# A change to a kernel

A Trainium2 kernel in Tile. Each change is traced through the code before it is run; then its result is given, and at the end why.

## The kernel

This version passes the check below. Lines that stand in the diff are not repeated here, as marked.

~~~python
from contextlib import ExitStack
import concourse.bass as bass
import concourse.tile as tile
from concourse import mybir
from concourse.masks import make_identity
from concourse._compat import with_exitstack
F32 = mybir.dt.float32
F32R = mybir.dt.float32r
BF16 = mybir.dt.bfloat16
AF = mybir.ActivationFunctionType
ALU = mybir.AluOpType
AX = mybir.AxisListType
# ... lines 13 to 50 stand in the diff
    dve.tensor_copy(identb, ident)
# ... lines 52 to 69 stand in the diff
        sp.dma_start(raw[:, 0:full, :], w[0:128 * full].rearrange("(k p) c -> p k c", p=128))
        if rows % 128:
            sp.dma_start(raw[0:rows % 128, full, :], w[128 * full:rows])
        hi = cp.tile([128, nk, C], F32R, name=nm + "h")
        lo = cp.tile([128, nk, C], F32R, name=nm + "l")
        for (p, k0, k1) in ((128, 0, full), (rows % 128, full, full + 1)):
            if p and k1 > k0:
# ... lines 77 to 415 stand in the diff
    ctx_ = np.asarray(inputs["ctx_2048"])
    NB = x.shape[0]
    g = lambda n: np.asarray(inputs["L0_xattn_" + n])
    text = ctx_[:, 0:TT]
    ip = ctx_[:, TT:].reshape(NB * NI, E)
    cT = np.concatenate([text, text[:, 0:TP - TT]], axis=1).transpose(0, 2, 1)
    perm = []
    for m0, nh in ((0, 8), (8, 8), (16, 4)):
        perm += [(m0 + j) * DH + d for d in range(DH) for j in range(nh)]
    perm = np.array(perm)
    sel = np.zeros((NB * NI, NB * 80), np.float32)
    for b in range(NB):
        for h in range(H):
            for n in range(NI):
                sel[NI * b + n, 80 * b + NI * h + n] = 1.0
    msk = np.zeros((80, C), np.float32)
    for h in range(H):
        msk[NI * h:NI * h + NI, DH * h:DH * h + DH] = 1.0
    arrays = {
        "x": x, "xT": x.reshape(NB * S, C).T, "cT": cT, "ipT": ip.T, "ipN": ip,
        "fs": np.asarray(inputs["fside_S_0"]).reshape(S, 1),
        "wq": g("W_q")[:, perm], "wk": g("W_k")[:, perm], "wv": g("W_v"),
        "wki": g("W_k_ip")[:, perm], "wvi": g("W_v_ip"), "wo": g("W_out"),
        "bo": g("b_out").reshape(1, C), "sel": sel, "msk": msk,
    }
    return {k: np.ascontiguousarray(v) for k, v in arrays.items()}
def kernel(**inputs):
    import concourse.bacc as _bacc
    from concourse.bass_utils import run_bass_kernel_spmd as _run
    nc = _bacc.Bacc("TRN2", target_bir_lowering=False, num_devices=1)
    arrays = _layout(inputs)
    args = [nc.dram_tensor(f"in_{n}", a.shape, mybir.dt.from_np(a.dtype), kind="ExternalInput").ap()
            for n, a in arrays.items()]
    out = nc.dram_tensor("out_0", arrays["x"].shape, F32, kind="ExternalOutput").ap()
    with tile.TileContext(nc) as tc:
        xattn_kernel(tc, *args, out)
    r = _run(nc, [{f"in_{n}": a for n, a in arrays.items()}], core_ids=[0])
    return r.results[0]["out_0"]
~~~

## The check

Each version is built for the chip and then run in the instruction-level simulator with its race detector on. The run must end, and the outputs must be finite and agree with the reference within bounds. A version can fail by a data race, a semaphore race, a deadlock, NaN or inf, wrong values, a read of memory that it has not written, or a refusal by the build. The simulator fills memory that was never written with NaN and refuses most reads of bytes that still belong to an earlier tile. Tile gives a tile its slot at its first write; tiles of one tag take their slots in the order in which the code first writes them, while other ready work may be reordered; a deadlock over slots is found when the kernel is built. The race detector takes semaphore waits and drains, with what follows from them, as order. Queue order serves between TensorE's matmuls and transposes, except in the row-tile case below; on another engine it does not order a compute instruction's write after an earlier compute instruction's read, whatever the distance. It also counts as data races, when nothing orders them, two engines on one PSUM bank and 32-partition quadrant, reads included; two matmuls from different row tiles of one tiling mode into one bank and quadrant; and two Pool instructions in which different Q7 cores both read or both write the same 16 partitions, the cores being counted from each operand's start partition. A wait on an engine's compute instruction covers its earlier compute instructions. Most reads of SBUF or PSUM bytes last written under another tensor's name are refused, padding included.

## Change 1, to the kernel above

~~~diff
--- before.py
+++ after.py
@@ -13,38 +13,87 @@
 PSUM = bass.MemoryType.PSUM
 S, C, E, H, DH = 112, 320, 512, 20, 16
 TT, NI = 371, 4
-TP = 384
+TP = TT + 1
 XW = NI + TP
 EK = E // 128
 CK = ((0, 128), (1, 128), (2, 64))
-TK = ((0, 128), (1, 128), (2, 115))
-UB = 276
-UW = 944
-ZW = DH + NI + TT + 1
+T0 = (0, 116, 244)
+TN = (116, 128, 127)
+TE = (116, 244, 372)
+US = 264
+UO = DH + NI
+UW = 2 * US + UO + TE[2]
+MC = 4
 LEAD = 10
+STEP = 980.0
 EPS = 1e-12
+DBG = True
 @with_exitstack
 def xattn_kernel(ctx: ExitStack, tc: tile.TileContext, x, xT, cT, ipT, ipN, fs,
                  wq, wk, wv, wki, wvi, wo, bo, sel, msk, out):
     nc = tc.nc
-    ctx.enter_context(tc.manual_schedule())
     NB = x.shape[0]
+    NH = NB * H
     NTOK = ipN.shape[0]
     pe, act, dve, pool, sp = nc.tensor, nc.scalar, nc.vector, nc.gpsimd, nc.sync
+    ctx.enter_context(tc.manual_schedule())
     cp = ctx.enter_context(tc.tile_pool(name="cp", bufs=1))
+    p1 = ctx.enter_context(tc.tile_pool(name="p1", bufs=1))
     p2 = ctx.enter_context(tc.tile_pool(name="p2", bufs=2))
     p3 = ctx.enter_context(tc.tile_pool(name="p3", bufs=3))
     pn_pool = ctx.enter_context(tc.tile_pool(name="pn", bufs=LEAD + 2))
     psS = ctx.enter_context(tc.tile_pool(name="psS", bufs=2, space=PSUM))
-    psT = ctx.enter_context(tc.tile_pool(name="psT", bufs=2, space=PSUM))
+    psT = ctx.enter_context(tc.tile_pool(name="psT", bufs=1, space=PSUM))
     psZ = ctx.enter_context(tc.tile_pool(name="psZ", bufs=2, space=PSUM))
+    psM = ctx.enter_context(tc.tile_pool(name="psM", bufs=1, space=PSUM))
     psA = ctx.enter_context(tc.tile_pool(name="psA", bufs=2, space=PSUM))
+    todo = {}
+    now = [0]
+    def at(delay, eng, fn):
+        todo.setdefault((now[0] + delay, eng), []).append(fn)
+    def run(eng):
+        for fn in todo.pop((now[0], eng), []):
+            fn()
+    def run_all():
+        while todo:
+            for eng in "avp":
+                run(eng)
+            now[0] += 1
+    class Chain:
+        LAG = {"vv": 0, "va": 1, "vm": 2, "vp": 1, "av": 1, "am": 2, "aa": 0, "ma": 0, "mv": 0, "mm": 0,
+               "pv": 2, "pp": 1, "pm": 1, "ap": 1, "mp": 1, "pa": 1}
+        def __init__(self):
+            self.ops, self.ready, self.last = [], 0, None
+        def add(self, *ops):
+            if not self.ops:
+                self.last = None
+            self.ops.extend(ops)
+        def take(self, eng):
+            if not self.ops or self.ops[0][0] != eng:
+                return None
+            if self.last and now[0] < self.last[1] + self.LAG[self.last[0] + eng]:
+                return None
+            op = self.ops.pop(0)
+            op[1]()
+            self.last = (eng, now[0])
+            return op[2] if len(op) > 2 else 0
+        def drain(self):
+            while self.ops:
+                self.ops.pop(0)[1]()
+    mq, gq, dq = Chain(), Chain(), Chain()
+    def trickle(n=1):
+        for _ in range(n):
+            for q in (mq, gq, dq):
+                if q.take("v") is not None:
+                    break
     def pA():
         return psA.tile([128, 512], F32, tag="A", name="pa")
+    def pM():
+        return psM.tile([128, 512], F32, tag="M", name="pm")
     def pcopy(dst, src):
         pool.tensor_scalar(dst, src, 1.0, 1.0, ALU.mult, ALU.mult)
     def slot(u):
-        return u[:, 0:3 * UB].rearrange("p (k w) -> p k w", w=UB)[:, :, 0:DH]
+        return u[:, 0:3 * US].rearrange("p (k w) -> p k w", w=US)[:, :, 0:DH]
     ident = cp.tile([128, 128], F32, name="ident")
     make_identity(nc, ident)
     identb = cp.tile([128, 128], BF16, name="identb")
@@ -52,18 +101,22 @@
     half = cp.tile([128, H], F32, name="half")
     dve.memset(half, 0.5)
     KS = [cp.tile([99, H, XW], BF16, name=f"KS{i}") for i in range(2)]
-    QS = [cp.tile([99, H, S], BF16, name=f"QS{i}") for i in range(2)]
-    for t in KS:
-        dve.memset(t[96:99], 1.0)
+    QS = [cp.tile([99, H * S + 16], BF16, name=f"QS{i}") for i in range(2)]
+    QV = [t[:, 0:H * S].rearrange("p (h s) -> p h s", s=S) for t in QS]
     PL = [cp.tile([128, 3, 128], BF16, name=f"PL{i}") for i in range(3)]
-    for t in PL:
-        dve.memset(t, 0.0)
     U = [[cp.tile([128, 2, UW], F32R, name=f"U{i}{j}") for j in range(2)] for i in range(2)]
     Ub = [[cp.tile([128, UW], BF16, name=f"Ub{i}{j}") for j in range(2)] for i in range(2)]
-    for i in range(2):
-        dve.memset(U[i][0][:, :, DH + NI + 128:UB].bitcast(F32), 0.0)
-        dve.memset(Ub[i][0][:, DH + NI + 128:UB], 0.0)
-    def load_split(w, nk, nm, hl=None):
+    def fill_constants():
+        for t in KS:
+            pool.memset(t[96:99], 1.0)
+        for t in QS:
+            dve.memset(t[0:96, H * S:], 0.0)
+        for t in PL:
+            dve.memset(t[:, :, S:128], 0.0)
+        for i in range(2):
+            dve.memset(U[i][0][:, :, UO + TE[0]:US].bitcast(F32), 0.0)
+            dve.memset(Ub[i][0][:, UO + TE[0]:US], 0.0)
+    def load_split(w, nk, nm):
         rows = w.shape[0]
         raw = p2.tile([128, 4, C], F32, tag="V", name="wraw")
         full = rows // 128
@@ -77,339 +130,491 @@
                 act.copy(hi[0:p, k0:k1], raw[0:p, k0:k1])
                 dve.tensor_tensor(lo[0:p, k0:k1], raw[0:p, k0:k1], hi[0:p, k0:k1].bitcast(F32), ALU.subtract)
         return hi, lo
-    WKh, WKl = load_split(wk, 4, "wk")
-    WQh, WQl = load_split(wq, 3, "wq")
-    WVh, WVl = load_split(wv, 4, "wv")
-    WOh, WOl = load_split(wo, 3, "wo")
     fst = cp.tile([S, 1], F32, name="fst")
-    sp.dma_start(fst, fs)
     bob = cp.tile([S, C], F32, name="bob")
-    sp.dma_start(bob, bo.to_broadcast((S, C)))
     mskt = cp.tile([80, C], F32, name="mskt")
-    sp.dma_start(mskt, msk)
-    ipTt = p2.tile([128, EK, NTOK], F32, tag="ah", name="ipTt", bufs=1)
-    sp.dma_start(ipTt, ipT.rearrange("(k p) t -> p k t", p=128))
-    ipNt = p2.tile([NTOK, E], F32, tag="xr", name="ipNt", bufs=1)
-    sp.dma_start(ipNt, ipN)
     iph = cp.tile([128, EK, NTOK], F32R, name="iph")
     ipl = cp.tile([128, EK, NTOK], F32R, name="ipl")
     kip = cp.tile([128, 3, 3, NTOK], BF16, name="kip")
     vip = cp.tile([NTOK, C], F32, name="vip")
-    ss = cp.tile([NTOK, 1], F32, name="ss")
-    ipj = p2.tile([NTOK, E], F32, tag="xh", name="ipj", bufs=1)
-    dve.scalar_tensor_tensor(out=ipj, in0=ipNt, scalar=1.0, in1=ipNt, op0=ALU.mult, op1=ALU.mult, accum_out=ss)
-    pool.tensor_tensor(ss, ss, half[0:NTOK, 0:1], ALU.pow)
-    dve.tensor_scalar(ss, ss, EPS, None, ALU.max)
-    dve.reciprocal(ss, ss)
-    dve.tensor_scalar(ipj, ipNt, ss, None, ALU.mult)
-    pt = pA()
-    for k in range(EK):
-        pe.transpose(pt[:, k * NTOK:(k + 1) * NTOK], ipj[:, k * 128:(k + 1) * 128], ident[0:NTOK, 0:NTOK])
-    ptv = pt[:, 0:EK * NTOK].rearrange("p (k t) -> p k t", k=EK)
-    act.copy(iph, ptv)
-    dve.tensor_tensor(ipl, ptv, iph.bitcast(F32), ALU.subtract)
-    wraw = p2.tile([128, 4, C], F32, tag="V", name="wraw")
-    sp.dma_start(wraw, wki.rearrange("(k p) c -> p k c", p=128))
-    for mt, m in CK:
+    def image_tokens():
+        ipTt = p1.tile([128, EK, NTOK], F32, tag="ah", name="ipTt")
+        sp.dma_start(ipTt, ipT.rearrange("(k p) t -> p k t", p=128))
+        ipNt = p1.tile([NTOK, E], F32, tag="qp", name="ipNt")
+        sp.dma_start(ipNt, ipN)
+        ss = cp.tile([NTOK, 1], F32, name="ss")
+        ipj = p1.tile([NTOK, E], F32, tag="xl", name="ipj")
+        dve.scalar_tensor_tensor(out=ipj, in0=ipNt, scalar=1.0, in1=ipNt, op0=ALU.mult, op1=ALU.mult, accum_out=ss)
+        pool.tensor_tensor(ss, ss, half[0:NTOK, 0:1], ALU.pow)
+        dve.tensor_scalar(ss, ss, EPS, None, ALU.max)
+        dve.reciprocal(ss, ss)
+        dve.tensor_scalar(ipj, ipNt, ss, None, ALU.mult)
+        pt = pA()
+        for k in range(EK):
+            pe.transpose(pt[:, k * NTOK:(k + 1) * NTOK], ipj[:, k * 128:(k + 1) * 128], ident[0:NTOK, 0:NTOK])
+        ptv = pt[:, 0:EK * NTOK].rearrange("p (k t) -> p k t", k=EK)
+        act.copy(iph, ptv)
+        dve.tensor_tensor(ipl, ptv, iph.bitcast(F32), ALU.subtract)
+        wraw = p2.tile([128, 4, C], F32, tag="V", name="wraw")
+        sp.dma_start(wraw, wki.rearrange("(k p) c -> p k c", p=128))
+        for mt, m in CK:
+            ps = pA()
+            for k in range(EK):
+                pe.matmul(ps[0:m, 0:NTOK], wraw[:, k, 128 * mt:128 * mt + m], ipTt[:, k], start=k == 0, stop=k == EK - 1)
+            act.copy(kip[0:m, mt, 0], ps[0:m, 0:NTOK])
+            r1 = p1.tile([128, NTOK], F32, tag="kr", name="kr")
+            dve.tensor_tensor(r1[0:m], ps[0:m, 0:NTOK], kip[0:m, mt, 0], ALU.subtract)
+            dve.tensor_copy(kip[0:m, mt, 1], r1[0:m])
+            dve.tensor_tensor(kip[0:m, mt, 2], r1[0:m], kip[0:m, mt, 1], ALU.subtract)
+        wraw = p2.tile([128, 4, C], F32, tag="V", name="wraw")
+        sp.dma_start(wraw, wvi.rearrange("(k p) c -> p k c", p=128))
         ps = pA()
         for k in range(EK):
-            pe.matmul(ps[0:m, 0:NTOK], wraw[:, k, 128 * mt:128 * mt + m], ipTt[:, k], start=k == 0, stop=k == EK - 1)
-        act.copy(kip[0:m, mt, 0], ps[0:m, 0:NTOK])
-        r1 = p2.tile([128, NTOK], F32, tag="kr", name="kr", bufs=1)
-        dve.tensor_tensor(r1[0:m], ps[0:m, 0:NTOK], kip[0:m, mt, 0], ALU.subtract)
-        dve.tensor_copy(kip[0:m, mt, 1], r1[0:m])
-        dve.tensor_tensor(kip[0:m, mt, 2], r1[0:m], kip[0:m, mt, 1], ALU.subtract)
-    wraw = p2.tile([128, 4, C], F32, tag="V", name="wraw")
-    sp.dma_start(wraw, wvi.rearrange("(k p) c -> p k c", p=128))
-    ps = pA()
-    for k in range(EK):
-        pe.matmul(ps[0:NTOK, 0:C], ipTt[:, k], wraw[:, k], start=k == 0, stop=k == EK - 1)
-    act.copy(vip, ps[0:NTOK, 0:C])
-    V = {}
-    NM, LS, IPS, ZT, QQ = {}, {}, {}, {}, {}
-    PN, PH, QP = {}, {}, {}
-    seen = {"T": -1}
-    def qproj(g):
-        nb = min(2, NB - 2 * g)
-        w = nb * S
-        raw = p2.tile([128, 3, 2 * S], F32, tag="xr", name="xr", bufs=1)
+            pe.matmul(ps[0:NTOK, 0:C], ipTt[:, k], wraw[:, k], start=k == 0, stop=k == EK - 1)
+        act.copy(vip, ps[0:NTOK, 0:C])
+    V, QP, RAW, XR, XS = {}, {}, {}, {}, {}
+    NM, LS, IPS, ZT, QQ, RL, N2 = {}, {}, {}, {}, {}, {}, {}
+    PN, PF, PH, SP_, ZP, TPs = {}, {}, {}, {}, {}, {}
+    seen = {"T": -1, "Z": -1, "K": -1, "U": -1, "M": -1}
+    def fetch_ctx(b):
+        for k in range(EK):
+            raw = p1.tile([128, TP], F32, tag="craw", name="craw", bufs=4)
+            sp.dma_start(raw, cT[b, 128 * k:128 * k + 128])
+            RAW[b, k] = raw
+    def fetch_x(g):
+        w = min(2, NB - 2 * g) * S
+        raw = p1.tile([128, 3, 2 * S], F32, tag="xr", name="xr")
         sp.dma_start(raw[:, 0:2, 0:w], xT[0:256, 2 * g * S:2 * g * S + w].rearrange("(k p) t -> p k t", p=128))
         sp.dma_start(raw[0:64, 2, 0:w], xT[256:320, 2 * g * S:2 * g * S + w])
-        xh = p2.tile([128, 3, 2 * S], F32R, tag="xh", name="xh", bufs=1)
-        xl = p2.tile([128, 3, 2 * S], F32R, tag="xl", name="xl", bufs=1)
-        for k, p in CK:
-            act.copy(xh[0:p, k, 0:w], raw[0:p, k, 0:w])
-            dve.tensor_tensor(xl[0:p, k, 0:w], raw[0:p, k, 0:w], xh[0:p, k, 0:w].bitcast(F32), ALU.subtract)
-        QP[g] = qp = p2.tile([128, 3, 3, 2 * S], BF16, tag="qp", name="qp", bufs=1)
-        yield
+        XR[g] = raw
+    def qsplit(g):
+        w = min(2, NB - 2 * g) * S
+        raw = XR.pop(g)
+        xh = p1.tile([128, 3, 2 * S], F32R, tag="xh", name="xh")
+        xl = p1.tile([128, 3, 2 * S], F32R, tag="xl", name="xl")
+        XS[g] = xh, xl
+        for k0, k1, p in ((0, 2, 128), (2, 3, 64)):
+            at(0, "a", lambda k0=k0, k1=k1, p=p: act.copy(xh[0:p, k0:k1, 0:w], raw[0:p, k0:k1, 0:w]))
+            at(0, "v", lambda k0=k0, k1=k1, p=p: dve.tensor_tensor(
+                xl[0:p, k0:k1, 0:w], raw[0:p, k0:k1, 0:w], xh[0:p, k0:k1, 0:w].bitcast(F32), ALU.subtract))
+    def qproj(g):
+        w = min(2, NB - 2 * g) * S
+        xh, xl = XS.pop(g)
+        QP[g] = qp = p1.tile([128, 3, 3, 2 * S], BF16, tag="qp", name="qp")
         for mt, m in CK:
             ps = pA()
             n = 0
-            for a, b in ((WQh, xh), (WQh, xl), (WQl, xh)):
-                for k, p in CK:
+            for k, p in CK:
+                for a, b in ((WQh, xh), (WQl, xh), (WQh, xl)):
                     pe.matmul(ps[0:m, 0:w], a[0:p, k, 128 * mt:128 * mt + m], b[0:p, k, 0:w], start=n == 0, stop=n == 8)
                     n += 1
-                    if n % 2 == 0:
-                        yield
-            r1 = p2.tile([128, 2 * S], F32, tag="qr", name="qr", bufs=1)
-            act.activation(qp[0:m, mt, 0, 0:w], ps[0:m, 0:w], AF.Copy, scale=0.25)
-            dve.scalar_tensor_tensor(out=r1[0:m, 0:w], in0=ps[0:m, 0:w], scalar=0.25, in1=qp[0:m, mt, 0, 0:w],
-                                     op0=ALU.mult, op1=ALU.subtract)
-            pcopy(qp[0:m, mt, 1, 0:w], r1[0:m, 0:w])
-            pool.tensor_tensor(qp[0:m, mt, 2, 0:w], r1[0:m, 0:w], qp[0:m, mt, 1, 0:w], ALU.subtract)
-            yield
+                    yield 105
+            def evac(mt=mt, m=m, ps=ps):
+                r1 = p1.tile([128, 2 * S], F32, tag="qr", name="qr")
+                q1, q2, q3 = (qp[0:m, mt, j, 0:w] for j in range(3))
+                at(0, "a", lambda: act.activation(q1, ps[0:m, 0:w], AF.Copy, scale=0.25))
+                at(0, "v", lambda: dve.scalar_tensor_tensor(out=r1[0:m, 0:w], in0=ps[0:m, 0:w], scalar=0.25, in1=q1,
+                                                            op0=ALU.mult, op1=ALU.subtract))
+                at(1, "a", lambda: act.copy(q2, r1[0:m, 0:w]))
+                at(1, "p", lambda: pool.tensor_tensor(q3, r1[0:m, 0:w], q2, ALU.subtract))
+            evac()
     def qstack(b):
         qp, c0 = QP[b // 2], (b % 2) * S
+        assert seen["T"] >= H * (b - 1) - 1
         for mt, m in CK:
             for r, c in enumerate((0, 0, 1, 1, 0, 2)):
-                sp.dma_start(out=QS[b % 2][16 * r:16 * r + 16, 8 * mt:8 * mt + m // 16], in_=qp[0:m, mt, c, c0:c0 + S])
+                sp.dma_start(out=QV[b % 2][16 * r:16 * r + 16, 8 * mt:8 * mt + m // 16], in_=qp[0:m, mt, c, c0:c0 + S])
+    Xh = [p1.tile([128, XW], F32R, tag=f"Xh{k}", name=f"Xh{k}") for k in range(EK)]
+    Xl = [p1.tile([128, XW], F32R, tag=f"Xl{k}", name=f"Xl{k}") for k in range(EK)]
+    def split(b, k):
+        raw = RAW.pop((b, k))
+        e, n = ((pool, "p") if k % 2 else (dve, "v"))
+        at(0, "a", lambda: act.copy(Xh[k][:, NI:XW], raw))
+        at(0, "a", lambda: act.copy(Xh[k][:, 0:NI], iph[:, k, NI * b:NI * b + NI]))
+        at(0, n, lambda: e.tensor_tensor(Xl[k][:, NI:XW], raw, Xh[k][:, NI:XW].bitcast(F32), ALU.subtract))
+        at(0, "p", lambda: pcopy(Xl[k][:, 0:NI], ipl[:, k, NI * b:NI * b + NI].bitcast(F32)))
+        if k == EK - 1 and b + 1 < NB:
+            at(2, "p", lambda: fetch_ctx(b + 1))
     def kvg(b):
-        Xh = p2.tile([128, EK, XW], F32R, tag="Xh", name="Xh", bufs=1)
-        Xl = p2.tile([128, EK, XW], F32R, tag="Xl", name="Xl", bufs=1)
-        act.copy(Xh[:, :, 0:NI], iph[:, :, NI * b:NI * b + NI])
-        act.copy(Xl[:, :, 0:NI], ipl[:, :, NI * b:NI * b + NI])
-        yield
-        for k in range(EK):
-            raw = p2.tile([128, TP], F32, tag="craw", name="craw", bufs=3)
-            sp.dma_start(raw, cT[b, 128 * k:128 * k + 128])
-            act.copy(Xh[:, k, NI:XW], raw)
-            pool.tensor_tensor(Xl[:, k, NI:XW], raw, Xh[:, k, NI:XW].bitcast(F32), ALU.subtract)
-            yield
+        if b % 2 == 0:
+            qsplit(b // 2)
+        yield -1
+        if b % 2 == 0:
+            yield from qproj(b // 2)
+            if 2 * (b // 2 + 1) < NB:
+                at(2, "p", lambda: fetch_x(b // 2 + 1))
         for mt, m in CK:
             ps = pA()
             n = 0
-            for a, x_ in ((WKh, Xh), (WKl, Xh), (WKh, Xl)):
-                for k in range(EK):
-                    pe.matmul(ps[0:m, 0:TP], a[:, k, 128 * mt:128 * mt + m], x_[:, k, NI:XW], start=n == 0, stop=n == 11)
+            for k in range(EK):
+                for a, x_ in ((WKh, Xh), (WKl, Xh), (WKh, Xl)):
+                    pe.matmul(ps[0:m, 0:TP], a[:, k, 128 * mt:128 * mt + m], x_[k][:, NI:XW], start=n == 0, stop=n == 11)
                     n += 1
-                    yield
-            kp = p2.tile([128, 3, XW], BF16, tag="kp", name="kp")
-            r1 = p2.tile([128, TP], F32, tag="kr1", name="kr1", bufs=1)
-            act.copy(kp[0:m, 0, NI:XW], ps[0:m, 0:TP])
-            dve.tensor_tensor(r1[0:m], ps[0:m, 0:TP], kp[0:m, 0, NI:XW], ALU.subtract)
-            pcopy(kp[0:m, 1, NI:XW], r1[0:m])
-            pool.tensor_tensor(kp[0:m, 2, NI:XW], r1[0:m], kp[0:m, 1, NI:XW], ALU.subtract)
-            dve.tensor_copy(kp[0:m, :, 0:NI], kip[0:m, mt, :, NI * b:NI * b + NI])
-            assert seen["T"] >= H * (b - 1) - 1
-            nh = m // 16
-            for r, c in enumerate((0, 1, 0, 1, 2, 0)):
-                sp.dma_start(out=KS[b % 2][16 * r:16 * r + 16, 8 * mt:8 * mt + nh, :], in_=kp[0:m, c, :])
-            if mt == 0:
-                qstack(b)
-        Vt = p2.tile([128, 3, C], F32, tag="V", name="V")
-        V[b] = Vt
+                    yield 158
+            def evac(mt=mt, m=m, ps=ps):
+                kp = p2.tile([128, 3, XW], BF16, tag="kp", name="kp")
+                r1 = p1.tile([128, TP], F32, tag="kr1", name="kr1")
+                k1, k2, k3 = (kp[0:m, j, NI:XW] for j in range(3))
+                def stack(*rows):
+                    assert seen["T"] >= H * (b - 1) - 1
+                    for r, c in rows:
+                        sp.dma_start(out=KS[b % 2][16 * r:16 * r + 16, 8 * mt:8 * mt + m // 16, :], in_=kp[0:m, c, :])
+                at(0, "a", lambda: act.copy(k1, ps[0:m, 0:TP]))
+                at(0, "v", lambda: dve.tensor_tensor(r1[0:m], ps[0:m, 0:TP], k1, ALU.subtract))
+                at(0, "p", lambda: pcopy(kp[0:m, :, 0:NI], kip[0:m, mt, :, NI * b:NI * b + NI]))
+                at(0, "p", lambda: stack((0, 0), (2, 0), (5, 0)))
+                at(1, "a", lambda: act.copy(k2, r1[0:m]))
+                at(1, "p", lambda: pool.tensor_tensor(k3, r1[0:m], k2, ALU.subtract))
+                at(1, "p", lambda: stack((1, 1), (3, 1)))
+                at(2, "p", lambda: stack((4, 2)))
+                if mt == 2:
+                    at(2, "p", lambda: (seen.update(K=b), DBG and print("K", b, "at step", now[0])))
+                if mt == 0:
+                    at(2, "p", lambda: qstack(b))
+            while mt == 0 and seen["T"] < H * (b - 1) - 1:
+                yield -1
+            evac()
+        yield -1
+        yield -1
+        while seen["Z"] < H * (b - 1) - 1:
+            yield -1
+        V[b] = Vt = p2.tile([128, 3, C], F32, tag="V", name="V")
         u, ub = U[b % 2][0], Ub[b % 2][0]
         for t in range(3):
-            c0 = NI + 128 * t
-            w = NI + 128 * (t + 1) - (12 if t == 2 else 0)
+            c0, w = NI + T0[t], NI + TE[t]
             ps = pA()
             n = 0
-            for a, x_ in ((Xh, Xh), (Xl, Xh), (Xh, Xl)):
-                for k in range(EK):
-                    pe.matmul(ps[:, 0:w], a[:, k, c0:c0 + 128], x_[:, k, 0:w], start=n == 0, stop=n == 11)
+            for k in range(EK):
+                for a, x_ in ((Xh, Xh), (Xh, Xl), (Xl, Xh)):
+                    pe.matmul(ps[:, 0:w], a[k][:, c0:c0 + 128], x_[k][:, 0:w], start=n == 0, stop=n == 11)
                     n += 1
-                    yield
-            s0 = UB * t + DH
-            for (d0, d1, sc) in ((0, c0, 1.0), (c0, w, 0.5)):
-                act.activation(u[:, 0, s0 + d0:s0 + d1], ps[:, d0:d1], AF.Copy, scale=sc)
-                dve.scalar_tensor_tensor(out=u[:, 1, s0 + d0:s0 + d1], in0=ps[:, d0:d1], scalar=sc,
-                                         in1=u[:, 0, s0 + d0:s0 + d1].bitcast(F32), op0=ALU.mult, op1=ALU.subtract)
-            pcopy(ub[:, s0:s0 + w], u[:, 0, s0:s0 + w].bitcast(F32))
+                    yield max(w / 2.4, 107)
+            def evac(t=t, c0=c0, w=w, ps=ps):
+                s0 = US * t + DH
+                hi, lo = u[:, 0, s0:s0 + w], u[:, 1, s0:s0 + w]
+                for (d0, d1, sc) in ((0, c0, 1.0), (c0, w, 0.5)):
+                    at(0, "a", lambda d0=d0, d1=d1, sc=sc: act.activation(hi[:, d0:d1], ps[:, d0:d1], AF.Copy, scale=sc))
+                    at(0, "v", lambda d0=d0, d1=d1, sc=sc: dve.scalar_tensor_tensor(
+                        out=lo[:, d0:d1], in0=ps[:, d0:d1], scalar=sc, in1=hi[:, d0:d1].bitcast(F32),
+                        op0=ALU.mult, op1=ALU.subtract))
+                at(1, "p", lambda: pcopy(ub[:, s0:s0 + w], hi.bitcast(F32)))
+            evac()
             ps = pA()
             n = 0
-            for a, x_ in ((Xh, WVh), (Xl, WVh), (Xh, WVl)):
-                for k in range(EK):
-                    pe.matmul(ps[:, 0:C], a[:, k, c0:c0 + 128], x_[:, k], start=n == 0, stop=n == 11)
+            for k in range(EK):
+                for a, x_ in ((Xh, WVh), (Xh, WVl), (Xl, WVh)):
+                    pe.matmul(ps[:, 0:C], a[k][:, c0:c0 + 128], x_[:, k], start=n == 0, stop=n == 11)
                     n += 1
-                    yield
-            act.copy(Vt[:, t], ps[:, 0:C])
-        slots(H * b)
-        pool.dma_start(out=U[b % 2][1], in_=u)
-        sp.dma_start(out=Ub[b % 2][1], in_=ub)
-        yield
-    def prep(b):
-        if b % 2 == 0:
-            yield from qproj(b // 2)
-        yield from kvg(b)
-    def scores(i):
+                    if t == 2 and n % 3 == 0 and b + 1 < NB:
+                        split(b + 1, k)
+                    yield 135
+            at(0, "a", lambda t=t, ps=ps: act.copy(Vt[:, t], ps[:, 0:C]))
+        def last():
+            slots_hi(H * b)
+            slots_lo(H * b)
+            pool.dma_start(out=U[b % 2][1], in_=u)
+            sp.dma_start(out=Ub[b % 2][1], in_=ub)
+            seen["U"] = b
+            if DBG: print("U", b, "at step", now[0])
+        at(1, "p", last)
+        yield -1
+        yield -1
+    def scores_mm(i):
+        b, h = divmod(i, H)
+        SP_[i] = ps = psS.tile([128, 512], F32, tag="S", name="pss")
+        pe.matmul(ps[:, 0:NI + TT], QS[b % 2][0:96, h * S:h * S + 128], KS[b % 2][0:96, h, 0:NI + TT],
+                  start=True, stop=True)
+    def scores_max(i):
         b, h = divmod(i, H)
         if h == 0:
             NM[b] = p3.tile([S, H], F32, tag="nm", name="nm")
             LS[b] = p3.tile([S, H], F32, tag="ls", name="ls")
+        dve.tensor_reduce(NM[b][:, h:h + 1], SP_[i][0:S, NI:NI + TT], AX.X, ALU.max, negate=True)
+        if h % MC == MC - 1:
+            max_rows(i)
+    def scores_ip(i):
+        b, h = divmod(i, H)
+        if h == 0:
             IPS[b] = p3.tile([S, H, NI], F32, tag="ips", name="ips")
-        ps = psS.tile([S, 512], F32, tag="S", name="pss")
-        pe.matmul(ps[:, 0:NI + TT], QS[b % 2][0:96, h], KS[b % 2][0:96, h, 0:NI + TT],
-                  start=True, stop=True)
-        nm = NM[b][:, h:h + 1]
-        dve.tensor_reduce(nm, ps[:, NI:NI + TT], AX.X, ALU.max, negate=True)
-        pn = pn_pool.tile([S, TT + 1], F32, tag="pn", name="pn")
-        PN[i] = pn
-        act.copy(IPS[b][:, h], ps[:, 0:NI])
-        act.activation(pn[:, 0:TT], ps[:, NI:NI + TT], AF.Exp, bias=nm, accum_out=LS[b][:, h:h + 1])
-        if h % 5 == 4:
-            h0 = h - 4
-            nmv = NM[b][:, h0:h0 + 5]
-            m3 = p2.tile([S, 3, 5], BF16, tag="m3", name="m3")
-            r = p2.tile([S, 5], F32, tag="mr", name="mr")
-            dve.tensor_copy(m3[:, 0], nmv)
-            dve.tensor_tensor(r, nmv, m3[:, 0], ALU.subtract)
-            dve.tensor_copy(m3[:, 1], r)
-            dve.tensor_tensor(m3[:, 2], r, m3[:, 1], ALU.subtract)
-            pm = psA.tile([128, 1024], BF16, tag="A", name="pm")
-            pe.transpose(pm[0:15, 0:S], m3.rearrange("p a b -> p (a b)"), identb[0:S, 0:S])
-            mT = p2.tile([15, S], BF16, tag="mT", name="mT")
-            act.copy(mT, pm[0:15, 0:S])
-            sp.dma_start(out=QS[b % 2][96:99, h0:h0 + 5], in_=mT)
-    def probsT(i):
-        b, h = divmod(i, H)
+        act.copy(IPS[b][:, h], SP_[i][0:S, 0:NI])
+    def scores_exp(i):
+        b, h = divmod(i, H)
+        PN[i] = pn = pn_pool.tile([S, TP], F32, tag="pn", name="pn")
+        act.activation(pn[:, 0:TT], SP_.pop(i)[0:S, NI:NI + TT], AF.Exp, bias=NM[b][:, h:h + 1],
+                       accum_out=LS[b][:, h:h + 1])
+    def max_rows(i):
+        b, h = divmod(i, H)
+        h0 = h - MC + 1
+        nmv = NM[b][:, h0:h + 1]
+        m3 = p2.tile([S, 3, MC], BF16, tag="m3", name="m3")
+        r = p2.tile([S, MC], F32, tag="mr", name="mr")
+        mT = p2.tile([3 * MC, S], BF16, tag="mT", name="mT")
+        box = []
+        def tr():
+            box.append(psM.tile([128, 1024], BF16, tag="M", name="pm"))
+            pe.transpose(box[0][0:3 * MC, 0:S], m3.rearrange("p a b -> p (a b)"), identb[0:S, 0:S])
+        def ev():
+            act.copy(mT, box[0][0:3 * MC, 0:S])
+            sp.dma_start(out=QV[b % 2][96:99, h0:h + 1], in_=mT)
+            seen["M"] = i
+        mq.add(("v", lambda: dve.tensor_copy(m3[:, 0], nmv)),
+               ("v", lambda: dve.tensor_tensor(r, nmv, m3[:, 0], ALU.subtract)),
+               ("v", lambda: dve.tensor_copy(m3[:, 1], r)),
+               ("v", lambda: dve.tensor_tensor(m3[:, 2], r, m3[:, 1], ALU.subtract)),
+               ("m", tr, 100), ("a", ev))
+    def probs_mm(i):
+        b, h = divmod(i, H)
+        assert seen["M"] >= i
         seen["T"] = i
-        pt = psT.tile([128, 512], F32, tag="T", name="pt")
+        TPs[i] = pt = psT.tile([128, 512], F32, tag="T", name="pt")
         for k in range(3):
-            pe.matmul(pt[:, k * S:(k + 1) * S], KS[b % 2][0:99, h, NI + 128 * k:NI + 128 * k + 128],
-                      QS[b % 2][0:99, h], start=True, stop=True)
-        pf = p2.tile([128, 3, S], F32, tag="pf", name="pf")
-        act.activation(pf, pt[:, 0:3 * S].rearrange("p (k s) -> p k s", k=3), AF.Exp)
+            pe.matmul(pt[:, k * S:(k + 1) * S], KS[b % 2][0:99, h, NI + T0[k]:NI + T0[k] + 128],
+                      QV[b % 2][0:99, h], start=True, stop=True)
+    def probs_exp(i):
+        PF[i] = pf = p2.tile([128, 3, S], F32, tag="pf", name="pf")
+        act.activation(pf, TPs.pop(i)[:, 0:3 * S].rearrange("p (k s) -> p k s", k=3), AF.Exp)
+    def probs_hi(i):
         ph = p2.tile([128, 3, S], F32R, tag="ph", name="ph", bufs=3)
-        dve.tensor_copy(ph, pf)
-        pl = PL[i % 3]
-        pool.tensor_tensor(pl[:, :, 0:S], pf, ph.bitcast(F32), ALU.subtract)
-        PH[i] = (ph, pl)
-    def slots(i):
+        dve.tensor_copy(ph, PF[i])
+        PH[i] = (ph, PL[i % 3])
+    def probs_lo(i):
+        ph, pl = PH[i]
+        pool.tensor_tensor(pl[:, :, 0:S], PF.pop(i), ph.bitcast(F32), ALU.subtract)
+    def slots_hi(i):
         b, h = divmod(i, H)
         u, ub = U[b % 2][i % 2], Ub[b % 2][i % 2]
         vs = V[b][:, :, DH * h:DH * h + DH]
         act.copy(slot(u[:, 0]), vs)
+        act.copy(slot(ub), vs)
+    def slots_lo(i):
+        b, h = divmod(i, H)
+        u = U[b % 2][i % 2]
+        vs = V[b][:, :, DH * h:DH * h + DH]
         pool.tensor_tensor(slot(u[:, 1]), vs, slot(u[:, 0]).bitcast(F32), ALU.subtract)
-        pcopy(slot(ub), vs)
-    def mix(i):
+    PLAN = (("l", 2), ("h0", 2), ("h0", 0), ("l", 1), ("h1", 2), ("h0", 1), ("h1", 1), ("h1", 0), ("l", 0))
+    def mix_mm(i):
+        b, h = divmod(i, H)
+        ph, pl = PH.pop(i)
+        seen["Z"] = i
+        u, ub = U[b % 2][i % 2], Ub[b % 2][i % 2]
+        ZP[i] = z = psZ.tile([128, 512], F32, tag="Z", name="pz")
+        for n, (kind, k) in enumerate(PLAN):
+            w, kk, c0 = UO + TE[k], TN[k], US * k
+            st, sto = n == 0, n == len(PLAN) - 1
+            if kind == "l":
+                pe.matmul(z[:, 0:w], pl[0:kk, k], ub[0:kk, c0:c0 + w], start=st, stop=sto)
+            else:
+                pe.matmul(z[0:S, 0:w], ph[0:kk, k], u[0:kk, int(kind[1]), c0:c0 + w], start=st, stop=sto)
+    def mix_out(i):
         b, h = divmod(i, H)
         if h == 0:
-            ZT[b] = p2.tile([S, H, DH + NI], F32, tag="zt", name="zt")
             QQ[b] = p2.tile([S, H], F32, tag="qq", name="qq")
-        ph, pl = PH.pop(i)
-        u, ub = U[b % 2][i % 2], Ub[b % 2][i % 2]
-        z = psZ.tile([128, 512], F32, tag="Z", name="pz")
-        plan = (("l", 2), ("h0", 2), ("h0", 0), ("l", 1), ("h1", 2), ("h0", 1), ("h1", 1), ("h1", 0), ("l", 0))
-        for n, (kind, k) in enumerate(plan):
-            w = DH + NI + 128 * (k + 1) - (12 if k == 2 else 0)
-            kk = TK[k][1]
-            st, sto = n == 0, n == len(plan) - 1
-            if kind == "l":
-                pe.matmul(z[:, 0:w], pl[0:kk, k], ub[0:kk, UB * k:UB * k + w], start=st, stop=sto)
-            else:
-                pe.matmul(z[0:S, 0:w], ph[0:kk, k], u[0:kk, int(kind[1]), UB * k:UB * k + w], start=st, stop=sto)
-        jk = p2.tile([S, TT], BF16, tag="jk", name="jk", bufs=1)
-        dve.scalar_tensor_tensor(out=jk, in0=z[0:S, DH + NI:DH + NI + TT], scalar=1.0, in1=PN.pop(i)[:, 0:TT],
+        z = ZP.pop(i)
+        jk = p1.tile([S, TT], BF16, tag="jk", name="jk")
+        dve.scalar_tensor_tensor(out=jk, in0=z[0:S, UO:UO + TT], scalar=1.0, in1=PN.pop(i)[:, 0:TT],
                                  op0=ALU.mult, op1=ALU.mult, accum_out=QQ[b][:, h:h + 1])
-        act.copy(ZT[b][:, h], z[0:S, 0:DH + NI])
+        if h % 5 == 4:
+            norm(b, h - 4)
+    def mix_text(i):
+        b, h = divmod(i, H)
+        if h == 0:
+            ZT[b] = p2.tile([S, H, UO], F32, tag="zt", name="zt")
+        act.copy(ZT[b][:, h], ZP[i][0:S, 0:UO])
+    def norm(b, h0):
+        if h0 == 0:
+            RL[b] = p2.tile([S, H], F32, tag="rl", name="rl")
+            N2[b] = p2.tile([S, H], F32, tag="n2", name="n2")
+        hs = slice(h0, h0 + 5)
+        rl, n2, ls, qq = RL[b][:, hs], N2[b][:, hs], LS[b][:, hs], QQ[b][:, hs]
+        gq.add(("v", lambda: dve.reciprocal(rl, ls)),
+               ("v", lambda: dve.scalar_tensor_tensor(out=n2, in0=qq, scalar=2.0, in1=rl, op0=ALU.mult, op1=ALU.mult)),
+               ("v", lambda: dve.tensor_tensor(n2, n2, rl, ALU.mult)),
+               ("v", lambda: dve.tensor_scalar(n2, n2, 0.0, None, ALU.max)),
+               ("p", lambda: pool.tensor_tensor(n2, n2, half[0:S, 0:5], ALU.pow)))
     def finish(b):
-        xt = p2.tile([S, C], F32, tag="xt", name="xt", bufs=1)
-        sp.dma_start(xt, x[b])
-        selt = p2.tile([NTOK, 80], F32, tag="selt", name="selt", bufs=1)
-        sp.dma_start(selt, sel[:, 80 * b:80 * b + 80])
-        zt, qq, ls, ips = ZT.pop(b), QQ.pop(b), LS.pop(b), IPS.pop(b)
-        rl = p2.tile([S, H], F32, tag="rl", name="rl")
-        n2 = p2.tile([S, H], F32, tag="n2", name="n2")
-        dve.reciprocal(rl, ls)
-        dve.scalar_tensor_tensor(out=n2, in0=qq, scalar=2.0, in1=rl, op0=ALU.mult, op1=ALU.mult)
-        dve.tensor_tensor(n2, n2, rl, ALU.mult)
-        dve.tensor_scalar(n2, n2, 0.0, None, ALU.max)
-        pool.tensor_tensor(xt, xt, bob, ALU.add)
-        yield
-        pool.tensor_tensor(n2, n2, half[0:S], ALU.pow)
-        pv = pA()
-        pe.matmul(pv[0:80, 0:C], selt, vip, start=True, stop=True)
-        vbd = p2.tile([80, C], F32, tag="vbd", name="vbd", bufs=1)
-        dve.tensor_tensor(vbd, pv[0:80, 0:C], mskt, ALU.mult)
-        yield
-        yield
+        zt, ips, rl, n2 = ZT.pop(b), IPS.pop(b), RL.pop(b), N2.pop(b)
         fu = p2.tile([S, H, NI], F32, tag="fu", name="fu")
         m4 = p2.tile([S, H], F32, tag="m4", name="m4")
-        dve.tensor_scalar(n2, n2, EPS, None, ALU.max)
-        dve.reciprocal(n2, n2)
-        dve.scalar_tensor_tensor(out=n2, in0=n2, scalar=0.5, in1=rl, op0=ALU.mult, op1=ALU.mult)
-        dve.tensor_tensor(fu, zt[:, :, DH:DH + NI], n2.unsqueeze(2).to_broadcast((S, H, NI)), ALU.mult)
-        dve.tensor_tensor(fu, fu, ips, ALU.add)
-        dve.tensor_reduce(m4, fu, AX.X, ALU.max)
-        dve.tensor_tensor(fu, fu, m4.unsqueeze(2).to_broadcast((S, H, NI)), ALU.subtract)
-        yield
-        act.activation(fu, fu, AF.Exp)
-        yield
-        dve.tensor_reduce(m4, fu, AX.X, ALU.add)
-        dve.reciprocal(m4, m4)
-        dve.tensor_scalar(m4, m4, fst, None, ALU.mult)
-        dve.tensor_tensor(fu, fu, m4.unsqueeze(2).to_broadcast((S, H, NI)), ALU.mult)
-        yield
-        pp = pA()
-        pe.transpose(pp[0:80, 0:S], fu.rearrange("p h n -> p (h n)"), ident[0:S, 0:S])
-        pipT = p2.tile([80, S], F32, tag="pipT", name="pipT", bufs=1)
-        act.copy(pipT, pp[0:80, 0:S])
-        at = p2.tile([S, H, DH], F32, tag="at", name="at", bufs=1)
-        dve.tensor_tensor(at, zt[:, :, 0:DH], rl.unsqueeze(2).to_broadcast((S, H, DH)), ALU.mult)
-        yield
-        pi = pA()
-        pe.matmul(pi[0:S, 0:C], pipT, vbd, start=True, stop=True)
-        atf = at.rearrange("p h d -> p (h d)")
-        dve.tensor_tensor(atf, pi[0:S, 0:C], atf, ALU.add)
-        yield
-        pt = pA()
-        for k, p in CK:
-            pe.transpose(pt[0:p, k * S:(k + 1) * S], atf[:, 128 * k:128 * k + p], ident[0:S, 0:S])
-        ah = p2.tile([128, 3, S], F32R, tag="ah", name="ah", bufs=1)
-        al = p2.tile([128, 3, S], F32R, tag="al", name="al", bufs=1)
-        for k0, k1, p in ((0, 2, 128), (2, 3, 64)):
-            src = pt[0:p, k0 * S:k1 * S].rearrange("p (k s) -> p k s", s=S)
-            act.copy(ah[0:p, k0:k1], src)
-            dve.tensor_tensor(al[0:p, k0:k1], src, ah[0:p, k0:k1].bitcast(F32), ALU.subtract)
-        yield
-        po = pA()
-        n = 0
-        for a, w in ((ah, WOh), (ah, WOl), (al, WOh)):
+        xt = p1.tile([S, C], F32, tag="xt", name="xt")
+        at_ = p1.tile([S, H, DH], F32, tag="at", name="at")
+        atf = at_.rearrange("p h d -> p (h d)")
+        selt = p1.tile([NTOK, 80], F32, tag="selt", name="selt")
+        vbd = p1.tile([80, C], F32, tag="vbd", name="vbd")
+        pipT = p1.tile([80, S], F32, tag="pipT", name="pipT")
+        ah = p1.tile([128, 3, S], F32R, tag="ah", name="ah")
+        al = p1.tile([128, 3, S], F32R, tag="al", name="al")
+        ps = {}
+        def bc(t, n):
+            return t.unsqueeze(2).to_broadcast((S, H, n))
+        def start():
+            sp.dma_start(selt, sel[:, 80 * b:80 * b + 80])
+            sp.dma_start(xt, x[b])
+            dve.tensor_tensor(at_, zt[:, :, 0:DH], bc(rl, DH), ALU.mult)
+        def vmm():
+            ps["v"] = pM()
+            pe.matmul(ps["v"][0:80, 0:C], selt, vip, start=True, stop=True)
+        def tr1():
+            ps["t"] = pM()
+            pe.transpose(ps["t"][0:80, 0:S], fu.rearrange("p h n -> p (h n)"), ident[0:S, 0:S])
+        def imm():
+            ps["i"] = pM()
+            pe.matmul(ps["i"][0:S, 0:C], pipT, vbd, start=True, stop=True)
+        def tr2():
+            ps["a"] = pM()
             for k, p in CK:
-                pe.matmul(po[0:S, 0:C], a[0:p, k], w[0:p, k], start=n == 0, stop=n == 8)
-                n += 1
-        dve.tensor_tensor(xt, po[0:S, 0:C], xt, ALU.add)
-        sp.dma_start(out[b], xt)
-        yield
-    def drain(g):
-        for _ in g:
-            pass
-    NH = NB * H
-    drain(prep(0))
-    for i in range(min(LEAD, NH)):
-        scores(i)
-    for i in range(min(2, NH)):
-        probsT(i)
-    gens = {"a": None, "d": None}
-    OFF = 4
-    for i in range(NH):
-        b, h = divmod(i, H)
-        nb = (i + OFF) // H + 1
-        hh = (i + OFF) % H
-        if hh == 0 or i == 0:
-            if gens["a"] is not None:
-                drain(gens["a"])
-            gens["a"] = prep(nb) if nb < NB else None
+                pe.transpose(ps["a"][0:p, k * S:(k + 1) * S], atf[:, 128 * k:128 * k + p], ident[0:S, 0:S])
+        def src(k0, k1, p):
+            return ps["a"][0:p, k0 * S:k1 * S].rearrange("p (k s) -> p k s", s=S)
+        def ahi():
+            act.copy(ah[:, 0:2], src(0, 2, 128))
+            act.copy(ah[0:64, 2:3], src(2, 3, 64))
+        def alo(k0, k1, p):
+            dve.tensor_tensor(al[0:p, k0:k1], src(k0, k1, p), ah[0:p, k0:k1].bitcast(F32), ALU.subtract)
+        def omm():
+            ps["o"] = pM()
+            n = 0
+            for a, w in ((ah, WOh), (ah, WOl), (al, WOh)):
+                for k, p in CK:
+                    pe.matmul(ps["o"][0:S, 0:C], a[0:p, k], w[0:p, k], start=n == 0, stop=n == 8)
+                    n += 1
+        def end():
+            dve.tensor_tensor(xt, ps["o"][0:S, 0:C], xt, ALU.add)
+            sp.dma_start(out[b], xt)
+        tt, ts = dve.tensor_tensor, dve.tensor_scalar
+        dq.add(
+            ("v", start),
+            ("p", lambda: pool.tensor_tensor(xt, xt, bob, ALU.add)),
+            ("m", vmm, 540),
+            ("v", lambda: tt(vbd, ps["v"][0:80, 0:C], mskt, ALU.mult)),
+            ("v", lambda: ts(n2, n2, EPS, None, ALU.max)),
+            ("v", lambda: dve.reciprocal(n2, n2)),
+            ("v", lambda: dve.scalar_tensor_tensor(out=n2, in0=n2, scalar=0.5, in1=rl, op0=ALU.mult, op1=ALU.mult)),
+            ("v", lambda: tt(fu, zt[:, :, DH:UO], bc(n2, NI), ALU.mult)),
+            ("v", lambda: tt(fu, fu, ips, ALU.add)),
+            ("v", lambda: dve.tensor_reduce(m4, fu, AX.X, ALU.max)),
+            ("v", lambda: tt(fu, fu, bc(m4, NI), ALU.subtract)),
+            ("a", lambda: act.activation(fu, fu, AF.Exp)),
+            ("v", lambda: dve.tensor_reduce(m4, fu, AX.X, ALU.add)),
+            ("v", lambda: dve.reciprocal(m4, m4)),
+            ("v", lambda: ts(m4, m4, fst, None, ALU.mult)),
+            ("v", lambda: tt(fu, fu, bc(m4, NI), ALU.mult)),
+            ("m", tr1, 110),
+            ("a", lambda: act.copy(pipT, ps["t"][0:80, 0:S])),
+            ("m", imm, 540),
+            ("v", lambda: tt(atf, ps["i"][0:S, 0:C], atf, ALU.add)),
+            ("m", tr2, 340),
+            ("a", ahi),
+            ("v", lambda: alo(0, 2, 128)),
+            ("v", lambda: alo(2, 3, 64)),
+            ("m", omm, 1200),
+            ("v", end),
+        )
+    fetch_ctx(0)
+    WKh, WKl = load_split(wk, 4, "wk")
+    fetch_x(0)
+    WQh, WQl = load_split(wq, 3, "wq")
+    fill_constants()
+    sp.dma_start(fst, fs)
+    sp.dma_start(bob, bo.to_broadcast((S, C)))
+    sp.dma_start(mskt, msk)
+    image_tokens()
+    WVh, WVl = load_split(wv, 4, "wv")
+    WOh, WOl = load_split(wo, 3, "wo")
+    for k in range(EK):
+        split(0, k)
+    run_all()
+    for _ in kvg(0):
+        run_all()
+    run_all()
+    def prep_all():
+        for b in range(1, NB):
+            yield from kvg(b)
+    a_gen = prep_all()
+    for j in range(min(LEAD, NH)):
+        scores_mm(j)
+        scores_ip(j)
+        scores_max(j)
+        scores_exp(j)
+        if j >= MC:
+            mq.drain()
+    for j in range(2):
+        probs_mm(j)
+        probs_exp(j)
+        probs_hi(j)
+        probs_lo(j)
+    def force(what, b):
+        if seen[what] < b:
+            print("late", what, b)
+            while seen[what] < b:
+                if next(a_gen, -1) < 0:
+                    for key in sorted(todo, key=lambda k: (k[0], "avp".index(k[1]))):
+                        for fn in todo.pop(key):
+                            fn()
+    credit = 0.0
+    base = now[0]
+    for i in range(NH + LEAD):
+        now[0] = base + i
+        if i >= NH and not dq.ops:
+            break
+        b, h = divmod(i, H)
+        if i < NH:
+            if h == 0:
+                force("U", b)
+            credit += STEP
+            c = dq.take("m")
+            if c is not None:
+                credit -= c
+            while credit > 0:
+                c = next(a_gen, -1)
+                if c < 0:
+                    credit = min(credit, 0.0)
+                    break
+                credit -= c
+            mix_mm(i)
+            if i + 2 < NH:
+                probs_mm(i + 2)
+            if i + LEAD < NH:
+                force("K", (i + LEAD) // H)
+                scores_mm(i + LEAD)
+            mq.take("m")
+        else:
+            dq.take("m")
+        if 0 < i and i + LEAD - 1 < NH:
+            scores_exp(i + LEAD - 1)
+        mq.take("a")
+        if h + 1 < H and i < NH:
+            slots_hi(i + 1)
+        run("a")
+        if i < NH:
+            mix_text(i)
+        if i + 2 < NH:
+            probs_exp(i + 2)
         if i + LEAD < NH:
-            scores(i + LEAD)
-        if gens["a"] is not None:
-            cnt = 8 if h < 8 or hh < 10 else 6
-            for _ in range(cnt):
-                if next(gens["a"], "end") == "end":
-                    gens["a"] = None
-                    break
-        if gens["d"] is not None:
-            next(gens["d"], None)
+            scores_ip(i + LEAD)
+        dq.take("a")
+        trickle()
+        run("v")
+        trickle()
+        if i < NH:
+            mix_out(i)
+        trickle()
         if i + 2 < NH:
-            probsT(i + 2)
-        if h + 1 < H:
-            slots(i + 1)
-        mix(i)
-        if h == H - 1:
-            if gens["d"] is not None:
-                drain(gens["d"])
-            gens["d"] = finish(b)
-    drain(gens["d"])
+            probs_hi(i + 2)
+        trickle()
+        if i + LEAD < NH:
+            scores_max(i + LEAD)
+        trickle()
+        if h + 1 < H and i < NH:
+            slots_lo(i + 1)
+        if i + 2 < NH:
+            probs_lo(i + 2)
+        run("p")
+        gq.take("p") is None and dq.take("p")
+        if i < NH and h == H - 1:
+            assert not dq.ops, len(dq.ops)
+            gq.drain()
+            finish(b)
+    dq.drain()
 def _layout(inputs):
     import numpy as np
     x = np.asarray(inputs["x"])
~~~

### Trace

1. Hunks in order.
- Constants: `TP` 384→372, `XW` 376, token tiles `T0`/`TN`/`TE`, `US` 264, `UW` = 528+20+372 = 920, `MC` 4.
- Pools: new `p1` (bufs 1), `psT` 2→1, new `psM` (bufs 1, tag "M"); `at`/`run`/`Chain` defer the tracing of instructions.
- `QS` is flat with 16 padding columns; memsets move into `fill_constants`, the `KS` memset onto Pool.
- `image_tokens` reuses `p1` tags "ah", "qp", "xl".
- `Xh`/`Xl` become persistent per-k tiles; `craw` bufs 4; `kvg` defers evacuations.
- Scores, probs, slots and mix are split by engine; `finish` becomes chain `dq` using `pM()`.
- New main loop driven by `credit`.

2. PSUM: psS 2 + psT 1 + psZ 2 + psM 1 + psA 2 = 8 banks. `[128, 1024]` bf16 is 2 KiB, one bank. It fits.

3. Shapes.
- `scores_mm` at h=19 reads columns 2128..2256 of `QS`, width 2240+16 = 2256; `dve.memset(t[0:96, H * S:], 0.0)` writes the padding.
- `probs_mm` k=2 reads `KS` columns 248..376 = `XW`.
- Gram: t=0 has c0=4, w=120; t=1 has c0=120, w=248; t=2 has c0=248, w=376. The lhs slice 248..376 lies inside `Xh`.
- `u` writes: 16..136, 280..528, 544..920. The memset covers 136..264, and slots cover 0, 264 and 528 (16 wide each). All 920 columns are written before `pool.dma_start(out=U[b % 2][1], in_=u)`.
- Tile 0 holds tokens 0..127 on rows, but `TN[0]` = 116 limits the contraction; columns 4..120 are its diagonal block. Tiles 1 and 2 begin their halved block at c0. The triangular sum is consistent.

4. Prologue. `run_all` runs "a", then "v", then "p", so `xh` is written before `xl` reads it. `for _ in kvg(0): run_all()` flushes after every yield. `at(2,"p", fetch_ctx(1))` follows the four `split(0,k)` reads, so `craw`'s 4 slots are free. `qsplit(0)` follows `image_tokens`, so the "xl" and "qp" slots are released. In `kvg(0)` the waits compare -1 < -21 and pass. `split(b+1,k)` is queued after the last matmul that reads `Xh[k]` (n%3==0 at t=2).

5. First scores. For j=3, `max_rows(3)` queues; j=4 drains, giving M=3. j=7 queues and drains at once, giving M=7. `probs_mm(0)` and `probs_mm(1)` satisfy `seen["M"] >= i`.

6. `mq` timing in the loop. `scores_max(11)` occurs at i=1, then one trickle takes v1. At i=2 three trickles take v2..v4, with last=(v,2). "vm" lag 2 puts `tr` at i=4, and "ma" lag 0 puts `ev` at i=4, so M=11. `probs_mm(8)` comes at i=6, and the assert holds. In general group j finishes at i=j-7 and is first needed at i=j-5. `tr` and `ev` are traced in the same step, at i ≡ 0 mod 4.

7. psA rotation with deferred evacuation. A group ends in step s; its evac runs in `run("a")` and `run("v")` of step s. Can a third group begin within s? A full middle group costs 9×105 = 945 at the least. Credit per step is at most 980, so after the last matmul of group A (105) at most 875 of it is left, under 945. Other groups cost at least 12×107. `force` flushes only on negative yields, so it matters whether it triggers.
- `kvg(1)`: i=0 ends at `yield -1`. The first K group is 1896 and ends at i=2; T≥-1 passes. Three groups total 5688 and end near i=6, with K=1 at i=8. It is needed at i+10=20, i=10.
- The Gram and V work is 1284×2 + 1880 + 3×1620 = 9308, about 9.5 steps from i=8, so `last` falls near i=19, with U=1 needed at i=20. If late, `force` finishes a few matmuls and flushes at -1.
- `kvg(2)` starts near i=20 with qproj 2835 (3 steps) and K 5688 (6 steps). It ends near i=29, so K=2 lands at about i=31, but is needed at i=30. `force("K",2)` then triggers with at most the tail of mt=2 left, and flushes in sorted order. The sort keeps "a" before "p" within a delay.
- V for b=2 runs from about i=31 for 9.5 steps, so `force("U",2)` triggers at i=40 with about one group left. If two evacs are pending, only the Gram t=2 and V t=2 groups are live, which is two slots. With more backlog a third `pA()` could wait on an untraced read; the batch count NB is not printed.

8. psM, one slot, shared by `mq.tr` and the `dq` matmuls. Does a `tr` land between a `dq` write and its readers? `finish(b)` is queued at the end of step 19; trace steps by h of the next batch, where `mq` takes trickles at steps 1,5,9,… (last trickle) and 2,6,10,… (first three).
- Step 0: `start` runs on the first trickle; "vp" lag 1 puts the add at step 1 if `gq` does not take "p". `gq` was drained, so it goes.
- "pm" lag 1 puts `vmm` at step 2. `mq` takes three trickles, and `dq` takes `vbd` on the fourth ("mv" 0) and `ts` on the fifth. The slot is freed.
- Step 3: five trickles take reciprocal, stt, mult, add, reduce.
- Step 4: `tr`/`ev`, then the subtract on trickle 1. `norm` is added in `mix_out` (h=4), and `gq` takes the following trickles.
- Step 5: the Exp in `dq.take("a")`; "av" lag 1.
- Step 6: `mq` takes three trickles, `dq` two (reduce, reciprocal).
- Step 7: ts, tt, with last=(v,7).
- Step 9: `tr1`, then the `pipT` copy the same step. "am" lag 2 gives `imm` at 11, with its add at step 11.
- Step 13: `tr2` and `ahi`. "av" lag 1 moves to step 14, where `mq` takes three trickles; `norm` is added at h=14, so `gq` takes trickles four and five.
- Step 15: `gq` takes two, then `alo` twice. No `tr` falls in steps 13..15.
- Step 17: `omm`, then `end` on the first trickle.
No `tr` falls inside a live `dq` tile, and `assert not dq.ops` holds at h=19.

9. `norm` drain. `norm(b,15)` at h=19 is completed by `gq.drain()` before `finish` pops `RL` and `N2`. `mix_text(i)` reads `ZP[i]` before `mix_out` pops it. Both read one bank from two engines, and Tile serialises same-bank pairs within a tensor.

10. Slots of `pn`: 12 bufs. At step i, `scores_exp(i+9)` runs before `mix_out(i)`, so 10 are live. psS: `scores_mm(i+10)` is traced before `scores_exp(i+9)`, so 2 are live. psT: `probs_exp(i+2)` runs in the same step. `ph` with bufs 3 holds i+1 and i+2. `u` of `U[b%2]` is rewritten only after `seen["Z"] >= H*(b-1)-1`. The "V" tag has 2 bufs, and V[b-2]'s last slot read precedes that point.

11. Operand legality. `pool.memset(t[96:99])` and `pcopy` touch SBUF only. `pcopy` into F32R `Xl` is a Pool write of that dtype, like the Pool subtract into it. Matmul widths 372, 376, 120 and 248 are even. SBUF changes are small: `KS`, `U` and `X` shrink, while `craw` gains one slot.

12. Weighing. No certain fault appears. The riskiest new access is the single psM bank, closed by the step pattern in step 8, where `mq.take("m")` and `mq.take("a")` share a step. A remaining possibility is a psA slot deadlock under a long `force` backlog. The forecast is a pass.

Verdict before the run: it passes the check (chance of passing: 66 in 100).

### Result

The version deadlocked.

~~~text
DeadlockException: Deadlock detected!
Tile qr_1637 (needed by I-1666, InstTensorScalarPtr from kernel.py::216) is waiting for a slot of tag 'qr' (without tag= or offset=, a tile's tag is its name) of pool 'p1' (bufs=1); all of that tag's slots are held by qr_1584.
Tile pa_1729 (needed by I-1730, InstMatmult from kernel.py::251) is waiting for a slot of tag 'A' of pool 'psA' (bufs=2); all of that tag's slots are held by pa_1585, pa_1638.
If the tiles on a line above must be live at the same time, raise bufs= for their tag or give some of them another tag.
  line 655, in kernel: with tile.TileContext(nc) as tc:
~~~

## Trying a fix

The message's first line is the root: `qr_1637` (I-1666, the DVE write of `r1`) waits for `qr_1584`. In `qproj(1)` one step's credit traces ten matmuls, so the first group's evacuation falls at i=20 and the second's at i=21. At i=21 `run("v")` writes the new `r1`, but the old one's last read, `q3`, is only in `run("p")`, behind `probs_lo` on Pool. That waits for `probs_hi`, behind the new `r1` on DVE: a cycle. `pa_1585` and `pa_1638` stay unread, so `pa_1729` starves. The change's `at(1, "p", ...)` with one `qr` slot set it off. In this order the first `r1` must outlive the second one's first write, so two slots are needed. `kr1` has the same form, one slot and a last read deferred by `at(1, "p", ...)`, so it gets two slots as well.

~~~diff
--- before.py
+++ after.py
@@ -211,5 +211,5 @@
                     yield 105
             def evac(mt=mt, m=m, ps=ps):
-                r1 = p1.tile([128, 2 * S], F32, tag="qr", name="qr")
+                r1 = p1.tile([128, 2 * S], F32, tag="qr", name="qr", bufs=2)
                 q1, q2, q3 = (qp[0:m, mt, j, 0:w] for j in range(3))
                 at(0, "a", lambda: act.activation(q1, ps[0:m, 0:w], AF.Copy, scale=0.25))
@@ -254,5 +254,5 @@
             def evac(mt=mt, m=m, ps=ps):
                 kp = p2.tile([128, 3, XW], BF16, tag="kp", name="kp")
-                r1 = p1.tile([128, TP], F32, tag="kr1", name="kr1")
+                r1 = p1.tile([128, TP], F32, tag="kr1", name="kr1", bufs=2)
                 k1, k2, k3 = (kp[0:m, j, NI:XW] for j in range(3))
                 def stack(*rows):
~~~

With two slots a new `r1` needs only the one before the last, whose Pool read belongs to an earlier step, so DVE no longer waits on Pool work behind its own. The cost is 896 + 1488 = 2384 bytes per partition before padding, about 2,400 with it; a rough total stays near 205 of 208 KiB for a modest batch count. Remaining risks are that total, and `force("K", 2)` at i=30, which traces all the Gram and V groups before flushing; engine order there shows no cycle. Chance of passing: 75 in 100.

The patched version passed the check.

The run confirms that two slots on "qr" and "kr1" let the build and check pass; the patched version was not run on a chip. The patch cures the fault for the check and gives up only about 2,400 bytes per partition. The "kr1" half is not proven alone. "`pa_1585` and `pa_1638` stay unread" overstates: ScalarE's `q1` read of the former precedes the cycle.

## Why change 1 failed

The rule that decides the case comes from the message and the code: with `bufs=1`, a tag's next tile gets its slot only after the last use of the earlier one, and here the queues put that use behind the new write. The earlier kernel also had one "qr" slot, but traced all four evacuation instructions of a group before the next `r1` was written; the prologue's `run_all()` does the same.

On a chip. The build stops while the instructions are being ordered, so no program exists and nothing reaches a chip.

The trace in hindsight. No step counted slots for "qr". Step 10 covers `pn`, psS, psT, `ph`, the rewrite of `u` and "V" only, and step 1 passes `p1` as "new `p1` (bufs 1)".

Step 7 had the numbers, "9×105 = 945" and "at most 980", but applied them to psA alone. It states "its evac runs in `run("a")` and `run("v")` of step s", which ignores the two `at(1, ...)` reads of `r1`. It is also inexact: `evac()` is called when the generator resumes after the last `yield`, which can be a step later.

Step 7 is also false in its forecast that `force("K", 2)` meets "at most the tail of mt=2 left", with V for b=2 running from about i=31. By the printed costs the last K evacuation is queued at i=29. At i=30 `force` therefore runs through every Gram and V group of b=2 before its first flush, as the try says. That flush also sets U=2, so `force("U", 2)` finds nothing to do at i=40.

Writing out one main-loop step, with `run("v")` before `probs_hi`, `probs_lo` and `run("p")`, would have shown the next `r1` written ahead of the old one's last read.

Step 12 is false in "No certain fault appears", and it ranks the single psM bank as the riskiest access, though the message names no tile of `psM`. Its psA deadlock "under a long `force` backlog" is a different mechanism. The patched version keeps `psA` and `force` unchanged, and that fault did not arise in its run.

To carry over. When a change defers the reads of a tile to a later step of a hand-written schedule, list for each of its tags the step and position of a tile's last read against the first write of the tile that takes its slot: the next one with `bufs=1`, and, where the tiles are released in the order of their first writes, the n-th next with n slots. If the write is traced first, follow the queues between the two for a cycle.
